# Last head group: early quantisation of the final share, dense-branch bias adds placed between mask steps on GpSimd, and a per-chunk staging buffer

A Trainium2 kernel in raw Bass, reviewed for correctness before it was run.

## The reference

~~~python
import numpy as np
import jax
import jax.numpy as jnp
def _softmax(x, axis=-1):
    return jax.nn.softmax(x, axis=axis)
def _gelu(x):
    return jax.nn.gelu(x, approximate=True)
def _silu(x):
    return jax.nn.silu(x)
def _sigmoid(x):
    return jax.nn.sigmoid(x)
def _layernorm(x, axis=-1, eps=1e-05):
    m = jnp.mean(x, axis=axis, keepdims=True)
    v = jnp.var(x, axis=axis, keepdims=True)
    return (x - m) / jnp.sqrt(v + eps)
def _scatter_add(tgt, idx, src, axis=0):
    return tgt.at[idx].add(src)
def _segment_sum(src, seg, n):
    return jax.ops.segment_sum(src, seg, n)
kernel_name = 'mk_prb_d1_jaxref_r8_747e66'
def setup_inputs(seed: int=0):
    np.random.seed(seed)
    _w = jnp.asarray
    def _L0_attn_setup():
        import jax, jax.numpy as jnp
        import numpy as np
        D_MODEL = 128
        NUM_HEADS = 16
        D_K = D_MODEL // NUM_HEADS
        BATCH, SEQ = (2, 256)
        key = jax.random.key(seed)
        k = jax.random.split(key, 5)
        std = np.sqrt(2.0 / (D_MODEL + D_MODEL)).astype(np.float32)
        return {'x': jax.random.normal(k[0], (BATCH, SEQ, D_MODEL), dtype=jnp.float32), 'WQ': jax.random.normal(k[1], (D_MODEL, D_MODEL), dtype=jnp.float32) * std, 'WK': jax.random.normal(k[2], (D_MODEL, D_MODEL), dtype=jnp.float32) * std, 'WV': jax.random.normal(k[3], (D_MODEL, D_MODEL), dtype=jnp.float32) * std, 'WO': jax.random.normal(k[4], (D_MODEL, D_MODEL), dtype=jnp.float32) * std}
    _L0_attn_in = _L0_attn_setup()
    def _L0_ffn_setup():
        import jax, jax.numpy as jnp
        import numpy as np
        FEATURES = 128
        D_IN = 128
        def fp8_gemm_optimized(x, input_scale, kernel, kernel_scale):
            s_in = input_scale[0]
            s_k = kernel_scale[0]
            x_q = (x.astype(jnp.float32) / s_in).astype(jnp.float8_e4m3fn)
            k_q = (kernel.astype(jnp.float32) / s_k).astype(jnp.float8_e4m3fn)
            y = jnp.dot(x_q.astype(jnp.float32), k_q.astype(jnp.float32), preferred_element_type=jnp.float32)
            return y * (s_in * s_k)
        key = jax.random.key(seed)
        kx, kk, kb = jax.random.split(key, 3)
        x = jax.random.normal(kx, (4, 1024, D_IN), dtype=jnp.float32)
        limit = np.sqrt(6.0 / (D_IN + FEATURES)).astype(np.float32)
        kernel = jax.random.uniform(kk, (D_IN, FEATURES), dtype=jnp.float32, minval=-limit, maxval=limit).astype(jnp.bfloat16)
        input_scale = jnp.ones((1,), dtype=jnp.float32)
        kernel_scale = jnp.ones((1,), dtype=jnp.float32)
        bias = jnp.zeros((FEATURES,), dtype=jnp.bfloat16)
        return {'x': x, 'kernel': kernel, 'input_scale': input_scale, 'kernel_scale': kernel_scale, 'bias': bias}
    _L0_ffn_in = _L0_ffn_setup()
    _d = {'L0_attn_x': _L0_attn_in['x'], 'L0_attn_WQ': _L0_attn_in['WQ'], 'L0_attn_WK': _L0_attn_in['WK'], 'L0_attn_WV': _L0_attn_in['WV'], 'L0_attn_WO': _L0_attn_in['WO'], 'L0_ffn_kernel': _L0_ffn_in['kernel'], 'L0_ffn_input_scale': _L0_ffn_in['input_scale'], 'L0_ffn_kernel_scale': _L0_ffn_in['kernel_scale'], 'L0_ffn_bias': _L0_ffn_in['bias']}
    _x0 = _d['L0_attn_x']
    _d['L0_attn_x'] = jax.random.normal(jax.random.fold_in(jax.random.key(seed), 1), (2, 1024, 128), dtype=_x0.dtype)
    del _x0
    return _d
def reference(L0_attn_x, L0_attn_WQ, L0_attn_WK, L0_attn_WV, L0_attn_WO, L0_ffn_kernel, L0_ffn_input_scale, L0_ffn_kernel_scale, L0_ffn_bias):
    def _L0_attn_ref(x, WQ, WK, WV, WO):
        import jax, jax.numpy as jnp
        import numpy as np
        D_MODEL = 128
        NUM_HEADS = 16
        D_K = D_MODEL // NUM_HEADS
        BATCH, SEQ = (2, 256)
        B, S, E = x.shape
        mask = jnp.where(jnp.triu(jnp.ones((S, S), dtype=bool), k=1), -jnp.inf, 0.0).astype(x.dtype)
        def heads(W):
            return (x @ W).reshape(B, S, NUM_HEADS, D_K).transpose(0, 2, 1, 3)
        Q, K, V = (heads(WQ), heads(WK), heads(WV))
        score = jnp.einsum('bhqd,bhkd->bhqk', Q, K) / jnp.sqrt(jnp.asarray(D_K, x.dtype))
        score = score + mask
        score = score - jnp.max(score, axis=-1, keepdims=True)
        score = jnp.exp(score)
        score = score / jnp.sum(score, axis=-1, keepdims=True)
        out = jnp.einsum('bhqk,bhkd->bhqd', score, V)
        out = out.transpose(0, 2, 1, 3).reshape(B, S, E)
        return out @ WO
    def _L0_ffn_ref(x, kernel, input_scale, kernel_scale, bias):
        import jax, jax.numpy as jnp
        import numpy as np
        FEATURES = 128
        D_IN = 128
        def fp8_gemm_optimized(x, input_scale, kernel, kernel_scale):
            s_in = input_scale[0]
            s_k = kernel_scale[0]
            x_q = (x.astype(jnp.float32) / s_in).astype(jnp.float8_e4m3fn)
            k_q = (kernel.astype(jnp.float32) / s_k).astype(jnp.float8_e4m3fn)
            y = jnp.dot(x_q.astype(jnp.float32), k_q.astype(jnp.float32), preferred_element_type=jnp.float32)
            return y * (s_in * s_k)
        dtype = jnp.bfloat16
        x = x.astype(dtype)
        orig_shape = x.shape
        x2 = x.reshape(-1, x.shape[-1])
        y = fp8_gemm_optimized(x2, input_scale, kernel, kernel_scale)
        y = y.astype(dtype) + bias
        return y.reshape(orig_shape[:-1] + (FEATURES,))
    x = L0_attn_x
    xn = _layernorm(x, axis=-1)
    x = x + _L0_attn_ref(xn, L0_attn_WQ, L0_attn_WK, L0_attn_WV, L0_attn_WO) + _L0_ffn_ref(xn, L0_ffn_kernel, L0_ffn_input_scale, L0_ffn_kernel_scale, L0_ffn_bias)
    return x
_drawn_inputs = setup_inputs
def setup_inputs(seed=0):
    import zlib
    import numpy as np
    out = dict(_drawn_inputs(seed))
    spreads = {'L0_ffn_bias': (0.0, 0.1)}
    factors = {}
    for name, (base, spread) in spreads.items():
        noise = np.random.default_rng([zlib.crc32(name.encode()), seed]).standard_normal(out[name].shape)
        drawn = base * np.exp(spread * noise) if base else spread * noise
        out[name] = jnp.asarray(drawn.astype(out[name].dtype))
    for name, factor in factors.items():
        out[name] = (out[name] * factor).astype(out[name].dtype)
    return out
~~~

## The kernel before

This version deadlocked:

~~~text
DeadlockException: Deadlock detected!
simulate(): machine quiescent with 19 timeline(s) still parked — deadlock:
  core 0 I-1161: parked on SemWait { wait: SyncWait { sync_type: semaphore, id: 155, ant_name: Some("ffn_done"), wait_mode: sem_ge_imm, wait_value: Some(1), wait_reg: None }, receive_overhead_ns: 8 }
  core 0 I-1163: parked on DeviceAcquire { device: Engine { engine: Activation, component: WAIT_STAGE }, role: OTHER, parts: DeviceParts { mask: 65535, mode: 0 } }
  core 0 I-2059: parked on SemWait { wait: SyncWait { sync_type: semaphore, id: 162, ant_name: Some("y_ready"), wait_mode: sem_ge_imm, wait_value: Some(1), wait_reg: None }, receive_overhead_ns: 7 }
  core 0 I-2061: parked on DeviceAcquire { device: Engine { engine: DVE, component: WAIT_STAGE }, role: OTHER, parts: DeviceParts { mask: 65535, mode: 0 } }
  core 0 I-3305: parked on DeviceAcquire { device: Engine { engine: PE, component: WAIT_STAGE }, role: OTHER, parts: DeviceParts { mask: 65535, mode: 0 } }
  core 0 I-3305: parked on SemWait { wait: SyncWait { sync_type: semaphore, id: 154, ant_name: Some("ffn_scaled"), wait_mode: sem_ge_imm, wait_value: Some(3), wait_reg: None }, receive_overhead_ns: 29 }
  core 0 I-3306: parked on DeviceAcquire { device: Engine { engine: PE, component: WAIT_STAGE }, role: OTHER, parts: DeviceParts { mask: 65535, mode: 0 } }
  core 0 I-3307: parked on DeviceAcquire { device: Engine { engine: PE, component: WAIT_STAGE }, role: OTHER, parts: DeviceParts { mask: 65535, mode: 0 } }
[cut]
~~~

~~~python
import concourse.bass as bass
from concourse import mybir
from contextlib import ExitStack
fp32 = mybir.dt.float32
bf16 = mybir.dt.bfloat16
fp8 = mybir.dt.float8e4
u32 = mybir.dt.uint32
ALU = mybir.AluOpType
ACT = mybir.ActivationFunctionType
AX = mybir.AxisListType
B, S, D = 2, 1024, 128
H = 16
DK = D // H
J = 4
GB = H // J
NG = B * GB
T = S // 128
C = 512
NC = S // C
TC = C // 128
NP = 3
SPLIT_ROWS = NP * NP * DK
PAD_ROWS = 96
MAX_ROWS = PAD_ROWS + NP
VW = 32
MASKED = -3.0e38
EPS = 1e-5
SCALE = float(DK) ** -0.5
BF16_ONES = 1.0019378662109375
FP8_TOP = 240.0
OVERFLOW = 7.3e35
P_RING = 6
FX = B * S // NG
FIRST = 2
S_RING = 2
A_RING = 3
UNUSED = A_RING + 1
def score_steps():
    steps = []
    for c in range(NC):
        first = TC * c
        for kb in range(first + 1):
            for pair in range(2):
                steps.append((c, [(C * n, 2 * pair + n, kb, 0, C, kb == first) for n in range(2)]))
        for pair in range(2):
            steps.append((c, [p for n in range(2) for p in (
                (C * n, 2 * pair + n, first + 1, 128, 384, True),
                (C * n + 384, 2 * pair + n, first + 3, 384, 128, True))]))
        steps.append((c, [(256 * j, j, first + 2, 256, 256, True) for j in range(J)]))
    return steps
def max_units():
    units = []
    for pair in (0, 2):
        for j in (pair, pair + 1):
            units.append((0, [(0, j, 3, 0, 4, True, None)]))
        for j in (pair, pair + 1):
            units.append((0, [(0, j, 2, 0, 3, True, None), (384, j, 0, 0, 1, True, None)]))
        units.append((0, [(256 * n, pair + n, 1, 0, 2, True, None) for n in range(2)]))
    for pair in (0, 2):
        for j in (pair, pair + 1):
            for i in range(4, 8):
                units.append((1, [(0, j, i, 0, 4, False, 0)]))
            units.append((1, [(0, j, 7, 4, 4, True, 1)]))
            units.append((1, [(0, j, 6, 4, 3, True, 1), (384, j, 4, 4, 1, True, 1)]))
        units.append((1, [(256 * n, pair + n, 5, 4, 2, True, 1) for n in range(2)]))
    return units
STEPS = score_steps()
MASKED_STEPS = [n for n, (_, pieces) in enumerate(STEPS) if pieces[0][5]]
NSTEP = len(STEPS)
UNITS = max_units()
N0 = sum(c == 0 for c, _ in UNITS)
TURN = "turn"
RING = UNITS[:N0 + 4] + [(TURN, 0)] + [*UNITS[N0 + 4:], (TURN, 1)]
RING_ADD = -len(RING) % A_RING
NR = len(RING) + RING_ADD
Q0_FREE = sum(c == 0 for c, _ in STEPS)
K0_FREE = Q0_FREE + 2 * TC
VALUES = {}
_s = 0
while _s < NSTEP:
    _n = 1 if _s + 1 == NSTEP or STEPS[_s + 1][0] != STEPS[_s][0] else 2
    VALUES[_s + _n - 1 + 2] = list(range(_s, _s + _n))
    _s += _n
O0_DONE = Q0_FREE - 1 + 2
LAST_PLACE = NSTEP + 1
PLACES = {}
for _n in range(len(RING) - 1):
    PLACES.setdefault(2 + _n * (LAST_PLACE - 2) // (len(RING) - 1), []).append(_n)
PLACES.setdefault(LAST_PLACE, []).append(len(RING) - 1)
def attention_kernel(nc, x, wq, wk, wv, wo, wf, s_in, s_k, bias, out):
    ctx = ExitStack()
    with ctx:
        def sb(name, shape, dt):
            return ctx.enter_context(nc.sbuf_tensor(name, shape, dt))
        def sem(name):
            return ctx.enter_context(nc.semaphore(name))
        parts_dram = nc.dram_tensor("parts_dram", (2, NC, NG, DK, NP, J, C), bf16, kind="Internal").ap()
        raw_dram = nc.dram_tensor("raw_dram", (NG, 128, S), fp32, kind="Internal").ap()
        xs = sb("xs", [128, B * T, D], fp32)
        xn = sb("xn", [128, B * T, D], fp32)
        stats = sb("stats", [128, B * T, 6], fp32)
        moments = sb("moments", [128, B * T, 2], fp32)
        std = sb("std", [128, B * T], fp32)
        rstd = sb("rstd", [128, B * T], fp32)
        eps = sb("eps", [128, 1], fp32)
        w_sb = sb("w_sb", [128, 4, D], fp32)
        w_qk = sb("w_qk", [128, 2, D], fp32)
        wf_sb = sb("wf_sb", [128, D], bf16)
        bias_sb = sb("bias_sb", [128, D], bf16)
        scales = sb("scales", [128, 2], fp32)
        inverse = sb("inverse", [128, 2], fp32)
        half_inverse = sb("half_inverse", [128, 2], fp32)
        scale_both = sb("scale_both", [128, 1], fp32)
        identf = sb("identf", [128, 128], fp32)
        mask_qk = sb("mask_qk", [128, C], bf16)
        xnT = sb("xnT", [128, B * S], fp32)
        parts = sb("parts", [128, 2, NP, B * S], bf16)
        rest = sb("rest", [128, 2, C], fp32)
        qk1 = sb("qk1", [128, 2, S], fp32)
        v_all = sb("v_all", [128, NG, T, 32], fp32)
        xq = sb("xq", [128, B * S], bf16)
        kq = sb("kq", [128, FX], bf16)
        f_x = sb("f_x", [128, FX], bf16)
        f_a = sb("f_a", [128, FX], fp32)
        f_b = sb("f_b", [128, FX], fp32)
        f_c = sb("f_c", [128, FX], fp32)
        f8_big = sb("f8_big", [128, FX], fp8)
        f8_small = sb("f8_small", [128, FX], fp8)
        qr = sb("qr", [128, 2, NC, J, C], bf16)
        kr = sb("kr", [128, 2, NC, J, C], bf16)
        vr = sb("vr", [128, 2, T, J, VW], fp32)
        probs = sb("probs", [128, P_RING, 2 * C], fp32)
        part_min = sb("part_min", [128, J * TC, 2], fp32)
        unused = sb("unused", [128, UNUSED, 2, C], bf16)
        neg_max = sb("neg_max", [128, NC, J * TC], fp32)
        max_rest = sb("max_rest", [J * TC, 128], fp32)
        max_parts = sb("max_parts", [J * TC, NC, NP, 128], bf16)
        raw_sb = sb("raw_sb", [128, NC, C], fp32)
        att = sb("att", [128, NC * B, C], fp32)
        sums = sb("sums", [128, NC * B, C], fp32)
        y_sb = sb("y_sb", [128, 2, TC, D], bf16)
        ffn = sb("ffn", [128, B * T, D], bf16)
        y_out = sb("y_out", [128, NC * B, TC, D], fp32)
        ps = ctx.enter_context(nc.psum_tensor("ps", [128, 8, C], fp32))
        ps_scores = ps[:, 0:4, :].rearrange("p (s b) c -> p s (b c)", s=S_RING)
        ps_max = ps[:, 4:7, :]
        ps_out = ps[:, 7, :]
        x_loaded = [sem(f"x_loaded{n}") for n in range(B * NC)]
        w_loaded = sem("w_loaded")
        f_loaded = sem("f_loaded")
        w_turned = sem("w_turned")
        consts_zero = sem("consts_zero")
        consts = sem("consts")
        rows_set = sem("rows_set")
        norm = sem("norm")
        std_ready = sem("std_ready")
        eps_set = sem("eps_set")
        xn_ready = sem("xn_ready")
        turned = sem("turned")
        xnT_ready = sem("xnT_ready")
        q_ready = sem("q_ready")
        k_ready = sem("k_ready")
        v_ready = sem("v_ready")
        hi_ready = sem("hi_ready")
        v_copied = sem("v_copied")
        qk1_ready = sem("qk1_ready")
        prep_chain = sem("prep_chain")
        part_ready = sem("part_ready")
        rest1_ready = sem("rest1_ready")
        middle_ready = sem("middle_ready")
        low_ready = sem("low_ready")
        stored = [sem(f"stored{c}") for c in range(NC)]
        row1_stored = sem("row1_stored")
        rows_loaded = [[sem(f"rows_loaded{s}{c}") for c in range(NC)] for s in range(2)]
        v_slot_ready = sem("v_slot_ready")
        scores_ready = sem("scores_ready")
        probs_ready = sem("probs_ready")
        probs_masked = sem("probs_masked")
        mask_begun = sem("mask_begun")
        max_begun = sem("max_begun")
        probs_free = sem("probs_free")
        out_ready = sem("out_ready")
        out_free = sem("out_free")
        raw_stored = [sem(f"raw_stored{c}") for c in range(NC)]
        bank_ready = sem("bank_ready")
        bank_free = sem("bank_free")
        max_ready = sem("max_ready")
        max_chain = sem("max_chain")
        max_split = sem("max_split")
        max_rows = [sem(f"max_rows{c}") for c in range(NC)]
        quantised = sem("quantised")
        ffn_ready = sem("ffn_ready")
        ffn_scaled = sem("ffn_scaled")
        ffn_done = sem("ffn_done")
        att_loaded = [sem(f"att_loaded{n}") for n in range(NC * B)]
        att_ready = sem("att_ready")
        fin_chain = sem("fin_chain")
        y_ready = sem("y_ready")
        y_used = sem("y_used")
        y_out_ready = sem("y_out_ready")
        out_stored = sem("out_stored")
        block = ctx.enter_context(nc.Block())
        x_tiles = x.rearrange("b (t p) d -> b p t d", p=128)
        out_tiles = out.rearrange("b (t p) d -> b p t d", p=128)
        NLOOP = (NG - 2) // 2
        def store_part(eng, t, b, c, p, done):
            eng.dma_start(parts_dram[t, c, b * GB:(b + 1) * GB, :, p, :, :].rearrange("g d j t -> (g d) j t"),
                          parts[:, t, p, b * S + c * C:b * S + (c + 1) * C]).then_inc(done, 16)
        @block.sync
        def _(sp):
            for n in range(B * NC):
                sp.dma_start(xs[:, n * TC:(n + 1) * TC, :], x_tiles[n // NC][:, (n % NC) * TC:(n % NC + 1) * TC, :]
                             ).then_inc(x_loaded[n], 16)
                if n == 0:
                    for m, w in enumerate((wq, wk, wv)):
                        sp.dma_start(w_sb[:, m, :], w).then_inc(w_loaded, 16)
            def load_rows(G, s, c, what):
                for r in range(NP):
                    o = NP * DK * r
                    if "q" in what:
                        sp.dma_start(qr[o:o + NP * DK, s, c, :, :],
                                     parts_dram[0, c, G].rearrange("d p j t -> (d p) j t")).then_inc(rows_loaded[s][c], 16)
                    if "k" in what:
                        sp.dma_start(kr[o:o + NP * DK, s, c, :, :].rearrange("a j t -> a (j t)"),
                                     parts_dram[1, c, G, :, r].rearrange("d j t -> d (j t)").unsqueeze(1)
                                     .broadcast_to([DK, NP, J * C])).then_inc(rows_loaded[s][c], 16)
            def store_raw(G, c, done):
                sp.wait_ge(out_free, done + 1)
                sp.dma_start(raw_dram[G, :, c * C:(c + 1) * C], raw_sb[:, c, :]).then_inc(raw_stored[c], 16)
            def store_max_rows(G, s, c):
                sp.wait_ge(max_split, NC * G + c + 1)
                for p in range(NP):
                    sp.dma_start(qr[PAD_ROWS + p:PAD_ROWS + p + 1, s, c, :, :].rearrange("a j t -> a (j t)"),
                                 max_parts[:, c, p, :]).then_inc(max_rows[c], 16)
            def group(G, s, loads, maxima):
                if loads:
                    sp.wait_ge(scores_ready, NSTEP * G + Q0_FREE)
                    load_rows(G + 2, s, 0, "q")
                store_raw(G, 0, NC * G + 1)
                if maxima:
                    store_max_rows(G + 1, 1 - s, 0)
                if loads:
                    sp.wait_ge(scores_ready, NSTEP * G + K0_FREE)
                    load_rows(G + 2, s, 0, "k")
                if maxima:
                    store_max_rows(G + 1, 1 - s, 1)
                if loads:
                    sp.wait_ge(scores_ready, NSTEP * (G + 1))
                    load_rows(G + 2, s, 1, "qk")
            def group_end(G):
                store_raw(G, 1, NC * G + 2)
            for t in range(2):
                for p in range(NP):
                    sp.wait_ge(part_ready, NP * t + p + 1)
                    store_part(sp, t, 0, 0, p, stored[0])
            sp.wait_ge(rows_set, 2)
            for c in range(NC):
                sp.wait_ge(stored[c], 16 * 2 * NP)
                load_rows(0, 0, c, "qk")
            store_max_rows(0, 0, 0)
            for c in range(NC):
                load_rows(1, 1, c, "qk")
            for t in range(2):
                for p in range(NP):
                    if p < 2:
                        sp.wait_ge((qk1_ready, middle_ready)[p], (2 * (NC - 1) + t + 1, t + 1)[p])
                    else:
                        sp.wait_ge(low_ready, t + 1)
                    for c in range(NC):
                        store_part(sp, t, 1, c, p, row1_stored)
            store_max_rows(0, 0, 1)
            sp.wait_ge(row1_stored, 16 * 2 * NP * NC)
            with sp.Fori(0, NLOOP) as it:
                for s in range(2):
                    group(2 * it + s, s, True, True)
                    group_end(2 * it + s)
            group(NG - 2, 0, False, True)
            group_end(NG - 2)
            def load_att(b, c):
                src = raw_dram[b * GB:(b + 1) * GB, :, c * C:(c + 1) * C].rearrange("g (j r) t -> (g j) r t", j=J)
                n = b * NC + c
                sp.dma_start(att[:, n, :], src[:, 0:DK, :]).then_inc(att_loaded[n], 16)
                sp.dma_start(sums[:, n, :], src[:, DK:2 * DK, :]).then_inc(att_loaded[n], 16)
            for c in range(NC):
                sp.wait_ge(raw_stored[c], 16 * (GB + 1))
                load_att(0, c)
            group(NG - 1, 1, False, False)
            sp.wait_ge(raw_stored[0], 16 * (NG + 1))
            load_att(1, 0)
            def store_out(n):
                sp.wait_ge(y_out_ready, n + 1)
                b, c = divmod(n, NC)
                sp.dma_start(out_tiles[b, :, c * TC:(c + 1) * TC, :], y_out[:, n, :, :]).then_inc(out_stored, 16)
            store_out(0)
            store_out(1)
            group_end(NG - 1)
            sp.wait_ge(raw_stored[1], 16 * (NG + 1))
            load_att(1, 1)
            store_out(2)
            store_out(3)
            sp.wait_ge(out_stored, 16 * NC * B)
        @block.gpsimd
        def _(pool):
            pool.memset(identf[:], 0.0).then_inc(consts_zero, 1)
            pool.memset(mask_qk[:], 0.0).then_inc(consts_zero, 1)
            pool.wait_ge(consts_zero, 2)
            pool.affine_select(out=identf[:], in_=identf[:], compare_op=ALU.not_equal, fill=1.0, base=0,
                               pattern=[[-1, 128]], channel_multiplier=1).then_inc(consts, 1)
            pool.affine_select(out=mask_qk[:, C - 128:], in_=mask_qk[:, C - 128:], compare_op=ALU.is_ge, fill=MASKED,
                               base=0, pattern=[[-1, 128]], channel_multiplier=1).then_inc(consts, 1)
            pool.wait_ge(consts, 2)
            pool.memset(kr[64:128].rearrange("p s c j t -> p (s c j t)").bitcast(fp32), BF16_ONES).then_inc(rows_set, 1)
            pool.wait_ge(rows_set, 1)
            pool.memset(qr[64:PAD_ROWS].rearrange("p s c j t -> p (s c j t)").bitcast(u32), 0).then_inc(rows_set, 1)
            pool.wait_ge(rows_set, 2)
            pool.memset(vr[:], 1.0).then_inc(rows_set, 1)
            for n, w in enumerate((s_in, s_k)):
                pool.dma_start(scales[:, n:n + 1], w.rearrange("(a n) -> a n", a=1).broadcast_to([128, 1])).then_inc(f_loaded, 16)
            pool.dma_start(bias_sb[:], bias.rearrange("(a n) -> a n", a=1).broadcast_to([128, D])).then_inc(f_loaded, 16)
            pool.dma_start(wf_sb[:], wf).then_inc(f_loaded, 16)
            pool.dma_start(w_sb[:, 3, :], wo).then_inc(f_loaded, 16)
            for t in range(2):
                for p in range(NP):
                    pool.wait_ge(part_ready, NC * NP + NP * t + p + 1)
                    store_part(pool, t, 0, 1, p, stored[1])
            for t in range(2):
                pool.wait_ge(qk1_ready, 2 * (NC - 1) + t + 1)
                pool.tensor_tensor(qk1[:, t, :], qk1[:, t, :], parts[:, t, 0, S:2 * S], ALU.subtract).then_inc(rest1_ready, 1)
            for t in range(2):
                pool.wait_ge(middle_ready, t + 1)
                pool.tensor_tensor(parts[:, t, 2, S:2 * S], qk1[:, t, :], parts[:, t, 1, S:2 * S], ALU.subtract
                                   ).then_inc(low_ready, 1)
            def mask_probs(G, step):
                c, pieces = STEPS[step]
                blocks = probs[:, step % P_RING, :]
                if len(pieces) == 2:
                    views = [blocks.rearrange("p (a b) -> p a b", a=2)[:, :, 0:128]]
                elif pieces[1][0] == 384:
                    views = [half.rearrange("p (a b) -> p a b", b=128)[:, 0:4:3, :] for half in (blocks[:, 0:C], blocks[:, C:2 * C])]
                else:
                    views = [blocks.rearrange("p (a b) -> p a b", a=4)[:, :, 0:128]]
                pool.wait_ge(probs_ready, NSTEP * G + step + 1)
                pool.sem_inc(mask_begun, 1)
                for view in views:
                    last = pool.affine_select(out=view, in_=view, compare_op=ALU.is_ge, fill=0.0, base=0,
                                              pattern=[[0, view.shape[1]], [1, 128]], channel_multiplier=-1)
                last.then_inc(probs_masked, 1)
            def quantise(src, dst, n):
                pool.tensor_scalar(f_a[:], src, half_inverse[:, n:n + 1], FP8_TOP, ALU.mult, ALU.min)
                pool.drain()
                pool.tensor_scalar(f_a[:], f_a[:], -FP8_TOP, None, ALU.max)
                pool.drain()
                pool.tensor_copy(f8_big[:], f_a[:], saturate=False)
                pool.drain()
                pool.tensor_copy(f_c[:], f8_big[:])
                pool.drain()
                pool.tensor_scalar(f_b[:], f_c[:], -0.5, 0.5, ALU.max, ALU.min)
                pool.drain()
                pool.tensor_tensor(f_c[:], f_c[:], f_b[:], ALU.subtract)
                pool.drain()
                pool.tensor_scalar(f_c[:], f_c[:], 2.0, None, ALU.mult)
                pool.drain()
                pool.tensor_scalar(f_a[:], src, inverse[:, n:n + 1], 1.0, ALU.mult, ALU.min)
                pool.drain()
                pool.tensor_scalar(f_a[:], f_a[:], -1.0, None, ALU.max)
                pool.drain()
                pool.tensor_copy(f8_small[:], f_a[:], saturate=False)
                pool.drain()
                pool.tensor_tensor(f_c[:], f_c[:], f8_small[:], ALU.add)
                pool.drain()
                pool.tensor_scalar(f_a[:], f_c[:], OVERFLOW, 0.0, ALU.mult, ALU.mult)
                pool.drain()
                return pool.tensor_tensor(dst, f_c[:], f_a[:], ALU.add)
            def group(G, last=False):
                for step in MASKED_STEPS:
                    if step >= FIRST:
                        mask_probs(G, step)
                    if step == Q0_FREE - 1:
                        pool.tensor_copy(f_x[:], xnT[:, bass.ts(G, FX)])
                        pool.drain()
                        done = quantise(f_x[:], xq[:, bass.ts(G, FX)], 0)
                        if last:
                            done.then_inc(quantised, 1)
                if not last:
                    for step in range(FIRST):
                        mask_probs(G + 1, step)
            pool.wait_ge(f_loaded, 16 * 5)
            pool.wait_ge(norm, NC * B + 1)
            pool.wait_ge(xnT_ready, B * NC)
            pool.tensor_copy(f_x[:, 0:D], wf_sb[:])
            pool.tensor_copy(f_x[:, D:2 * D], wf_sb[:])
            pool.drain()
            quantise(f_x[:], kq[:], 1)
            for step in range(FIRST):
                mask_probs(0, step)
            with pool.Fori(0, NLOOP) as it:
                for s in range(2):
                    group(2 * it + s)
            group(NG - 2)
            group(NG - 1, last=True)
            for n in range(B * NC):
                pool.wait_ge(ffn_scaled, n + 1)
                pool.tensor_tensor(ffn[:, n * TC:(n + 1) * TC, :], y_sb[:, n % 2, :, :],
                                   bias_sb[:, :].unsqueeze(1).broadcast_to([128, TC, D]), ALU.add).then_inc(ffn_done, 1)
        @block.scalar
        def _(act):
            def take_std(n):
                act.wait_ge(norm, n + 1)
                act.activation(std[:, n * TC:(n + 1) * TC], moments[:, n * TC:(n + 1) * TC, 1], ACT.Sqrt,
                               bias=eps[:, 0:1]).then_inc(std_ready, 1)
            def take_xnT(n):
                act.wait_ge(turned, n + 1)
                act.activation(xnT[:, n * C:(n + 1) * C], ps[:, TURN_BANKS[n], :], ACT.Copy).then_inc(xnT_ready, 1)
            def take_qk(n):
                for t, ready in enumerate((q_ready, k_ready)):
                    bank = ps[:, PREP_BANKS[n][t], :]
                    act.wait_ge(ready, n + 1)
                    hi = act.activation(parts[:, t, 0, n * C:(n + 1) * C], bank, ACT.Copy)
                    if n < NC:
                        hi.then_inc(hi_ready, 1)
                    else:
                        act.activation(qk1[:, t, (n - NC) * C:(n - NC + 1) * C], bank, ACT.Copy).then_inc(qk1_ready, 1)
            def take_v(n):
                b, c = divmod(n, NC)
                act.wait_ge(v_ready, n + 1)
                act.activation(v_all[:, b * GB:(b + 1) * GB, c * TC:(c + 1) * TC, :],
                               ps[:, PREP_BANKS[n][2], :].rearrange("p (t g e) -> p g t e", t=TC, g=GB), ACT.Copy
                               ).then_inc(v_copied, 1)
            act.wait_ge(eps_set, 1)
            take_std(0)
            act.wait_ge(w_loaded, 48)
            for n in range(2):
                act.activation(w_qk[:, n, :].rearrange("p (g d j) -> p g d j", g=GB, j=J),
                               w_sb[:, n, :].rearrange("p (g j d) -> p g d j", g=GB, j=J), ACT.Copy).then_inc(w_turned, 1)
            take_std(1)
            take_xnT(0)
            take_qk(0)
            take_xnT(1)
            take_v(0)
            take_qk(1)
            take_v(1)
            take_std(2)
            take_std(3)
            take_xnT(2)
            take_xnT(3)
            for n in (2, 3):
                take_qk(n)
                take_v(n)
            for t in range(2):
                act.wait_ge(rest1_ready, t + 1)
                act.activation(parts[:, t, 1, S:2 * S], qk1[:, t, :], ACT.Copy).then_inc(middle_ready, 1)
            def exp_step(G, n, step):
                act.wait_ge(scores_ready, n + 1)
                act.wait_ge(probs_free, n + 1)
                act.activation(probs[:, step % P_RING, :], ps_scores[:, step % S_RING, :], ACT.Exp,
                               scale=SCALE).then_inc(probs_ready, 1)
            def copy_v(G, s):
                act.activation(vr[:, s, :, :, 0:DK],
                               v_all[:, G, :, :].rearrange("p t (j d) -> p t j d", j=J), ACT.Copy).then_inc(v_slot_ready, 1)
            def copy_out(G, c):
                act.wait_ge(out_ready, NC * G + c + 1)
                act.sem_inc(probs_free, 1)
                act.wait_ge(raw_stored[c], 16 * (G + 1))
                act.activation(raw_sb[:, c, :], ps_out, ACT.Copy).then_inc(out_free, 1)
            def group(G, s, last=False):
                for step in range(2, NSTEP):
                    exp_step(G, NSTEP * G + step, step)
                    if step == 4 and not last:
                        act.wait_ge(probs_free, NSTEP * G + P_RING)
                        copy_v(G + 1, 1 - s)
                    if step == O0_DONE:
                        copy_out(G, 0)
                if not last:
                    for step in range(2):
                        exp_step(G, NSTEP * (G + 1) + step, step)
                    copy_out(G, 1)
            act.wait_ge(v_copied, 2)
            act.wait_ge(rows_set, 3)
            copy_v(0, 0)
            act.sem_inc(probs_free, P_RING)
            act.sem_inc(out_free, 1)
            act.sem_inc(raw_stored[0], 16)
            act.sem_inc(raw_stored[1], 16)
            for step in range(2):
                exp_step(0, step, step)
            with act.Fori(0, NLOOP) as it:
                for s in range(2):
                    group(2 * it + s, s)
            group(NG - 2, 0)
            for step in range(2, 7):
                exp_step(NG - 1, NSTEP * (NG - 1) + step, step)
            copy_out(NG - 1, 0)
            for step in range(7, NSTEP):
                exp_step(NG - 1, NSTEP * (NG - 1) + step, step)
                n = step - 7
                if n < B * NC:
                    act.wait_ge(ffn_ready, n + 1)
                    if n >= 2:
                        act.wait_ge(ffn_done, n - 1)
                    act.activation(y_sb[:, n % 2, :, :], ps_max[:, 0, :].rearrange("p (t d) -> p t d", d=D),
                                   ACT.Copy, scale=scale_both[:, 0:1]).then_inc(ffn_scaled, 1)
            copy_out(NG - 1, 1)
        @block.vector
        def _(dve):
            dve.memset(eps[:], EPS).then_inc(eps_set, 1)
            chain = 0
            def link(ins):
                nonlocal chain
                chain += 1
                ins.then_inc(prep_chain, 1)
                dve.wait_ge(prep_chain, chain)
            def layer_norm(n):
                dve.wait_ge(x_loaded[n], 16)
                tiles = range(n * TC, (n + 1) * TC)
                for t in tiles:
                    last = dve.bn_stats(stats[:, t, :], xs[:, t, :])
                link(last)
                for t in tiles:
                    last = dve.bn_aggr(moments[:, t, :], stats[:, t, :])
                last.then_inc(norm, 1)
                dve.wait_ge(std_ready, n + 1)
                link(dve.reciprocal(rstd[:, n * TC:(n + 1) * TC], std[:, n * TC:(n + 1) * TC]))
                for t in tiles:
                    dve.tensor_scalar(xn[:, t, :], xs[:, t, :], moments[:, t, 0:1], rstd[:, t:t + 1],
                                      ALU.subtract, ALU.mult).then_inc(xn_ready, 1)
            def split(c):
                for t in range(2):
                    bank = PREP_BANKS[c][t]
                    cols = slice(c * C, (c + 1) * C)
                    done = NC * NP * c + NP * t
                    dve.wait_ge(hi_ready, 2 * c + t + 1)
                    dve.tensor_tensor(rest[:, t, :], ps[:, bank, :], parts[:, t, 0, cols], ALU.subtract).then_inc(part_ready, 1)
                    dve.wait_ge(part_ready, done + 1)
                    dve.tensor_copy(parts[:, t, 1, cols], rest[:, t, :]).then_inc(part_ready, 1)
                    dve.wait_ge(part_ready, done + 2)
                    dve.tensor_tensor(parts[:, t, 2, cols], rest[:, t, :], parts[:, t, 1, cols], ALU.subtract).then_inc(part_ready, 1)
                    dve.wait_ge(part_ready, done + 3)
            layer_norm(0)
            layer_norm(1)
            split(0)
            split(1)
            layer_norm(2)
            layer_norm(3)
            dve.wait_ge(f_loaded, 16 * 5)
            link(dve.reciprocal(inverse[:], scales[:]))
            link(dve.tensor_scalar(half_inverse[:], inverse[:], 0.5, None, ALU.mult))
            dve.tensor_tensor(scale_both[:], scales[:, 0:1], scales[:, 1:2], ALU.mult).then_inc(norm, 1)
            CHAIN = 2 * 4 + 1
            def maxima(G):
                links = 0
                def linked(ins):
                    nonlocal links
                    links += 1
                    ins.then_inc(max_chain, 1)
                    dve.wait_ge(max_chain, CHAIN * G + links)
                for n, unit in enumerate(RING):
                    dve.wait_ge(bank_ready, NR * G + n + 1)
                    if unit[0] != TURN and unit[1][0][5]:
                        dve.sem_inc(max_begun, 1)
                    bank = ps_max[:, n % A_RING, :]
                    if unit[0] == TURN:
                        c = unit[1]
                        rows = bank[0:J * TC, 0:128]
                        if not (isinstance(G, int) and G == 0):
                            dve.wait_ge(max_rows[c], 16 * NP * G)
                        to = [max_parts[:, c, p, :] for p in range(NP)]
                        linked(dve.tensor_copy(to[0], rows))
                        ins = dve.tensor_tensor(max_rest[:], rows, to[0], ALU.subtract)
                        linked(ins)
                        dve.sem_inc(bank_free, 1 + (RING_ADD if n == len(RING) - 1 else 0))
                        linked(dve.tensor_copy(to[1], max_rest[:]))
                        linked(dve.tensor_tensor(to[2], max_rest[:], to[1], ALU.subtract))
                        dve.sem_inc(max_split, 1)
                        continue
                    for k, (col, j, i, _, blocks, diag, part) in enumerate(unit[1]):
                        src = bank[:, col:col + 128 * blocks]
                        at = j * TC + i % TC
                        to = neg_max[:, 0, at:at + 1] if part is None else part_min[:, at, part:part + 1]
                        if diag:
                            last = dve.tensor_tensor_reduce(
                                out=unused[:, n % UNUSED, k, 0:128 * blocks], in0=src,
                                in1=mask_qk[:, C - 128 * blocks:], scale=-1.0, scalar=-MASKED, op0=ALU.add,
                                op1=ALU.min, accum_out=to)
                        else:
                            last = dve.tensor_reduce(to, src, AX.X, ALU.max, negate=True)
                    last.then_inc(bank_free, 1)
                    if n == N0 - 1:
                        dve.wait_ge(bank_free, NR * G + n + 1 + A_RING)
                        dve.sem_inc(max_ready, 1)
                    if n == len(RING) - 2:
                        dve.wait_ge(bank_free, NR * G + n + 1 + A_RING)
                        linked(dve.tensor_reduce(neg_max[:, 1, :], part_min[:], AX.X, ALU.min))
                        dve.sem_inc(max_ready, 1)
            dve.sem_inc(bank_free, A_RING)
            maxima(0)
            with dve.Fori(0, NLOOP) as it:
                for s in range(2):
                    maxima(2 * it + s + 1)
            maxima(NG - 1)
            fin = 0
            def fin_link(ins):
                nonlocal fin
                fin += 1
                ins.then_inc(fin_chain, 1)
                dve.wait_ge(fin_chain, fin)
            def finish_att(n):
                dve.wait_ge(att_loaded[n], 32)
                fin_link(dve.reciprocal(sums[:, n, :], sums[:, n, :]))
                dve.tensor_tensor(att[:, n, :], att[:, n, :], sums[:, n, :], ALU.mult).then_inc(att_ready, 1)
            def finish_out(n):
                dve.wait_ge(y_ready, n + 1)
                tiles = slice(n * TC, (n + 1) * TC)
                ins = dve.tensor_tensor(y_out[:, n, :, :], ps_max[:, 1 + n % 2, :].rearrange("p (t d) -> p t d", d=D),
                                        xs[:, tiles, :], ALU.add)
                ins.then_inc(y_used, 1)
                dve.wait_ge(y_used, n + 1)
                dve.wait_ge(ffn_done, n + 1)
                dve.tensor_tensor(y_out[:, n, :, :], y_out[:, n, :, :], ffn[:, tiles, :], ALU.add).then_inc(y_out_ready, 1)
            finish_att(0)
            finish_att(1)
            finish_out(0)
            finish_out(1)
            finish_att(2)
            finish_out(2)
            finish_att(3)
            finish_out(3)
        @block.tensor
        def _(pe):
            pe.wait_ge(consts, 1)
            pe.wait_ge(w_loaded, 48)
            def turn_x(n):
                for i in range(TC):
                    pe.wait_ge(xn_ready, n * TC + i + 1)
                    last = pe.transpose(ps[:, TURN_BANKS[n], i * 128:(i + 1) * 128], xn[:, n * TC + i, :], identf[:])
                last.then_inc(turned, 1)
            def project_in(n):
                bq, bk, bv = PREP_BANKS[n]
                pe.wait_ge(xnT_ready, n + 1)
                moving = xnT[:, n * C:(n + 1) * C]
                pe.matmul(ps[:, bq, :], w_qk[:, 0, :], moving, start=True, stop=True).then_inc(q_ready, 1)
                pe.matmul(ps[:, bk, :], w_qk[:, 1, :], moving, start=True, stop=True).then_inc(k_ready, 1)
                if n >= NC:
                    pe.wait_ge(v_copied, n)
                for i in range(TC):
                    last = pe.matmul(ps[:, bv, i * 128:(i + 1) * 128], xnT[:, (n * TC + i) * 128:(n * TC + i + 1) * 128],
                                     w_sb[:, 2, :], start=True, stop=True)
                last.then_inc(v_ready, 1)
            turn_x(0)
            turn_x(1)
            pe.wait_ge(w_turned, 2)
            project_in(0)
            project_in(1)
            pe.wait_ge(v_copied, NC)
            pe.wait_ge(part_ready, 2 * NC * NP)
            turn_x(2)
            turn_x(3)
            def ring_unit(G, s, n):
                unit = RING[n]
                bank = ps_max[:, n % A_RING, :]
                if unit[0] == TURN:
                    c = unit[1]
                    pe.wait_ge(max_ready, NC * G + c + 1)
                    pe.wait_ge(bank_free, NR * G + n + 1)
                    pe.transpose(bank[0:J * TC, 0:128], neg_max[:, c, :], identf[:]).then_inc(
                        bank_ready, 1 + (RING_ADD if n == len(RING) - 1 else 0))
                    return
                c, pieces = unit
                pe.wait_ge(bank_free, NR * G + n + 1)
                for col, j, i, k0, nk, _, _ in pieces:
                    width = nk * 128
                    q0 = (i % TC) * 128
                    last = pe.matmul(bank[:, col:col + width], qr[0:PAD_ROWS, s, i // TC, j, q0:q0 + 128],
                                     kr[0:PAD_ROWS, s, k0 // TC, j, (k0 % TC) * 128:(k0 % TC) * 128 + width],
                                     start=True, stop=True)
                last.then_inc(bank_ready, 1)
            def pass_a(G, s, turn, ns):
                for n in ns:
                    if n == 0:
                        pe.wait_ge(rows_loaded[s][0], 16 * 2 * NP * (turn + 1))
                    if n == N0:
                        pe.wait_ge(rows_loaded[s][1], 16 * 2 * NP * (turn + 1))
                    ring_unit(G, s, n)
            def scores(G, s, n, step):
                c, pieces = STEPS[step]
                if step == 0 or step == Q0_FREE:
                    pe.wait_ge(max_rows[c], 16 * NP * (G + 1))
                if not (isinstance(n, int) and n < S_RING):
                    pe.wait_ge(probs_ready, n + 1 - S_RING)
                for col, j, kb, q0, width, _ in pieces:
                    to = ps_scores[:, step % S_RING, :]
                    last = pe.matmul(to[:, col:col + width],
                                     kr[0:MAX_ROWS, s, kb // TC, j, (kb % TC) * 128:(kb % TC) * 128 + 128],
                                     qr[0:MAX_ROWS, s, c, j, q0:q0 + width], start=True, stop=True)
                last.then_inc(scores_ready, 1)
            def values(G, s, place, between):
                steps = VALUES.get(place)
                if steps is None:
                    between()
                    return
                c = STEPS[steps[0]][0]
                first, final = steps[0] in (0, Q0_FREE), steps[-1] in (Q0_FREE - 1, NSTEP - 1)
                if steps[0] == 0:
                    pe.wait_ge(v_slot_ready, G + 1)
                if first:
                    pe.wait_ge(out_free, NC * G + c + 1)
                if steps[-1] in MASKED_STEPS:
                    pe.wait_ge(probs_masked, len(MASKED_STEPS) * G + MASKED_STEPS.index(steps[-1]) + 1)
                else:
                    pe.wait_ge(probs_ready, NSTEP * G + steps[-1] + 1)
                todo = sorted(((k, step, p) for step in steps for k, p in enumerate(
                    sorted(STEPS[step][1], key=lambda p: (p[2], p[1])))), key=lambda e: (e[2][2], e[2][1]))
                for m, (_, step, (col, j, kb, q0, width, _)) in enumerate(todo):
                    if m == len(todo) // 2:
                        between()
                    ins = pe.matmul(ps_out[32 * j:32 * j + 32, q0:q0 + width], vr[:, s, kb, j, :],
                                    probs[:, step % P_RING, col:col + width], start=(kb == 0), stop=(kb == TC * c + 2),
                                    skip_group_check=True)
                if final:
                    ins.then_inc(out_ready, 1)
                else:
                    ins.then_inc(probs_free, len(steps))
            def group(G, s, turn, following=True, extra=None):
                for place in range(2, NSTEP + 2):
                    if place < NSTEP:
                        scores(G, s, NSTEP * G + place, place)
                    elif following:
                        scores(G + 1, 1 - s, NSTEP * (G + 1) + place - NSTEP, place - NSTEP)
                    ns = PLACES.get(place, []) if following else []
                    last = ns[-1:] if place < LAST_PLACE else []
                    if place < LAST_PLACE:
                        pass_a(G + 1, 1 - s, turn, ns[:-1])
                    values(G, s, place, lambda: pass_a(G + 1, 1 - s, turn, last))
                    if place == LAST_PLACE:
                        pass_a(G + 1, 1 - s, turn, ns)
                    if extra:
                        extra(place)
            pass_a(0, 0, 0, range(3))
            project_in(2)
            pass_a(0, 0, 0, range(3, 9))
            pe.wait_ge(xnT_ready, B * NC)
            project_in(3)
            pass_a(0, 0, 0, range(9, len(RING)))
            pe.wait_ge(v_copied, B * NC)
            for step in range(2):
                scores(0, 0, step, step)
            with pe.Fori(0, NLOOP) as it:
                for s in range(2):
                    group(2 * it + s, s, it + s)
            group(NG - 2, 0, NG // 2 - 1)
            def dense(n):
                if n == 0:
                    pe.wait_ge(bank_free, NR * NG + A_RING)
                    pe.wait_ge(quantised, 1)
                else:
                    pe.wait_ge(ffn_scaled, n)
                for i in range(TC):
                    t = n * TC + i
                    last = pe.matmul(ps_max[:, 0, i * 128:(i + 1) * 128], xq[:, t * 128:(t + 1) * 128], kq[:, 0:D],
                                     start=True, stop=True)
                last.then_inc(ffn_ready, 1)
            def project(n):
                pe.wait_ge(att_ready, n + 1)
                if n >= 2:
                    pe.wait_ge(y_used, n - 1)
                if n == 0:
                    pe.wait_ge(f_loaded, 16 * 5)
                for i in range(TC):
                    last = pe.matmul(ps_max[:, 1 + n % 2, i * 128:(i + 1) * 128], att[:, n, i * 128:(i + 1) * 128],
                                     w_sb[:, 3, :], start=True, stop=True)
                last.then_inc(y_ready, 1)
            def last_group_extra(place):
                if 7 <= place < 7 + B * NC:
                    dense(place - 7)
                if place == 11:
                    project(0)
                if place == 13:
                    project(1)
            group(NG - 1, 1, 0, following=False, extra=last_group_extra)
            project(2)
            project(3)
PREP_BANKS = [(4, 5, 6), (7, 0, 1), (2, 3, 7), (0, 1, 7)]
TURN_BANKS = [0, 1, 0, 1]
_INS = ['L0_attn_x', 'L0_attn_WQ', 'L0_attn_WK', 'L0_attn_WV', 'L0_attn_WO', 'L0_ffn_kernel',
        'L0_ffn_input_scale', 'L0_ffn_kernel_scale', 'L0_ffn_bias']
def kernel(**inputs):
    import numpy as _np
    import concourse.bacc as _bacc
    from concourse import mybir as _mybir
    from concourse.bass_utils import run_bass_kernel_spmd as _run
    nc = _bacc.Bacc("TRN2", target_bir_lowering=False, num_devices=1)
    arrays, args = {}, []
    for name in _INS:
        a = _np.ascontiguousarray(inputs[name])
        arrays[f"in_{name}"] = a
        args.append(nc.dram_tensor(f"in_{name}", a.shape, _mybir.dt.from_np(a.dtype), kind="ExternalInput").ap())
    out = nc.dram_tensor("out", (B, S, D), fp32, kind="ExternalOutput").ap()
    attention_kernel(nc, *args, out)
    r = _run(nc, [arrays], core_ids=[0])
    return r.results[0]["out"]
~~~

## The change

The change runs the dense fp8 branch inside the last attention group without stalling the softmax pipeline. `y_sb` gets one slot per 512-token chunk, so ScalarE no longer waits for GpSimd before it scales the next chunk. GpSimd quantises the last share of the input before it enters the last group. It then does the four bias adds between that group's two runs of masked steps, where it would otherwise be idle.

~~~diff
--- before.py
+++ after.py
@@ -137,9 +137,9 @@
         max_parts = sb("max_parts", [J * TC, NC, NP, 128], bf16)
         raw_sb = sb("raw_sb", [128, NC, C], fp32)
         att = sb("att", [128, NC * B, C], fp32)
         sums = sb("sums", [128, NC * B, C], fp32)
-        y_sb = sb("y_sb", [128, 2, TC, D], bf16)
+        y_sb = sb("y_sb", [128, NC * B, TC, D], bf16)
         ffn = sb("ffn", [128, B * T, D], bf16)
         y_out = sb("y_out", [128, NC * B, TC, D], fp32)
         ps = ctx.enter_context(nc.psum_tensor("ps", [128, 8, C], fp32))
         ps_scores = ps[:, 0:4, :].rearrange("p (s b) c -> p s (b c)", s=S_RING)
@@ -370,18 +370,26 @@
                 pool.drain()
                 pool.tensor_scalar(f_a[:], f_c[:], OVERFLOW, 0.0, ALU.mult, ALU.mult)
                 pool.drain()
                 return pool.tensor_tensor(dst, f_c[:], f_a[:], ALU.add)
+            def quantise_share(n):
+                pool.tensor_copy(f_x[:], xnT[:, bass.ts(n, FX)])
+                pool.drain()
+                return quantise(f_x[:], xq[:, bass.ts(n, FX)], 0)
+            def add_bias(n):
+                pool.wait_ge(ffn_scaled, n + 1)
+                pool.tensor_tensor(ffn[:, n * TC:(n + 1) * TC, :], y_sb[:, n, :, :],
+                                   bias_sb[:, :].unsqueeze(1).broadcast_to([128, TC, D]), ALU.add).then_inc(ffn_done, 1)
             def group(G, last=False):
                 for step in MASKED_STEPS:
                     if step >= FIRST:
                         mask_probs(G, step)
                     if step == Q0_FREE - 1:
-                        pool.tensor_copy(f_x[:], xnT[:, bass.ts(G, FX)])
-                        pool.drain()
-                        done = quantise(f_x[:], xq[:, bass.ts(G, FX)], 0)
-                        if last:
-                            done.then_inc(quantised, 1)
+                        if not last:
+                            quantise_share(G)
+                        else:
+                            for n in range(B * NC):
+                                add_bias(n)
                 if not last:
                     for step in range(FIRST):
                         mask_probs(G + 1, step)
             pool.wait_ge(f_loaded, 16 * 5)
@@ -396,13 +404,10 @@
             with pool.Fori(0, NLOOP) as it:
                 for s in range(2):
                     group(2 * it + s)
             group(NG - 2)
+            quantise_share(NG - 1).then_inc(quantised, 1)
             group(NG - 1, last=True)
-            for n in range(B * NC):
-                pool.wait_ge(ffn_scaled, n + 1)
-                pool.tensor_tensor(ffn[:, n * TC:(n + 1) * TC, :], y_sb[:, n % 2, :, :],
-                                   bias_sb[:, :].unsqueeze(1).broadcast_to([128, TC, D]), ALU.add).then_inc(ffn_done, 1)
         @block.scalar
         def _(act):
             def take_std(n):
                 act.wait_ge(norm, n + 1)
@@ -494,11 +499,9 @@
                 exp_step(NG - 1, NSTEP * (NG - 1) + step, step)
                 n = step - 7
                 if n < B * NC:
                     act.wait_ge(ffn_ready, n + 1)
-                    if n >= 2:
-                        act.wait_ge(ffn_done, n - 1)
-                    act.activation(y_sb[:, n % 2, :, :], ps_max[:, 0, :].rearrange("p (t d) -> p t d", d=D),
+                    act.activation(y_sb[:, n, :, :], ps_max[:, 0, :].rearrange("p (t d) -> p t d", d=D),
                                    ACT.Copy, scale=scale_both[:, 0:1]).then_inc(ffn_scaled, 1)
             copy_out(NG - 1, 1)
         @block.vector
         def _(dve):
~~~

## The check

The check is the build for the chip, then a run in the instruction-level simulator with its race detector on. The run must end, and the outputs must be finite and agree with the reference within bounds. The ways it can end:

A. it passes
B. a data race: two accesses to the same memory (SBUF, PSUM or DRAM) that nothing orders, a PSUM bank conflict among them
C. a semaphore race: a wait that different increments can meet, or an increment or clear that is not ordered with a wait and can change what the wait sees
D. deadlock or hang: instructions wait on each other for ever, whether the build finds the cycle, the simulator stops, or the run times out
E. NaN or inf turns up in an output or on the way
F. wrong values: finite, but they differ from the reference by more than the check allows
G. a read of memory that was never written or still holds another tile's data, or an access out of bounds
H. the build refuses the kernel: no space, an operand or instruction that the hardware rules do not allow, or a check of the builder such as low-precision accumulation
I. the chip stops the program with an error

## The review, before the run

**Constants.** `NSTEP`=18, `Q0_FREE`=5, `MASKED_STEPS`=[0..4, 13..17], `NR`=39 and `P_RING`=6. Values run at places 3, 5, 6, 8, 10, 12, 14, 16, 18 and 19.

**Highest risk: the wait cycle that stopped the old version.** ScalarE waited on `ffn_done` at step 9. GpSimd signalled it only after masking step 17, which needs later exps. Both halves of that cycle are now gone.

- GpSimd: masks 0 and 1 of group 7 come at the end of `group(NG - 2)`. Then come `quantise_share(NG - 1)`, masks 2, 3, 4, the four adds, and masks 13 to 17.
- PE: `dense(0)` at place 7 needs `quantised`, which no longer sits behind any mask of steps 2 to 4. It also needs `bank_free` at 39·8+3, the exact total: 3 initially, then 36+1+2 per group.
- ScalarE: chunk n follows exp 7+n and `ffn_ready` n+1. Scores for step 7+n are issued before `dense(n)` at the same place.
- `dense(n)` waits `ffn_scaled` n, given after exp 6+n. Values at places 8 and 10 cover steps 5 to 8, which are unmasked, so PE needs nothing from GpSimd there.
- `add_bias(3)` needs `ffn_scaled` 4, after exp 10. Exp 10 needs five probabilities freed: places 3 and 5 free four, and `copy_out(NG-1, 0)` frees the fifth before step 7.
- Step 13 is masked after that. Place 16 is the first to need it, and exp 13 to 17 need frees only through place 14.

**Tail, which the old run did not complete.**

- `project(0)` and `project(1)` at places 11 and 13 need `att_ready` 1 and 2. Those loads are issued before SP enters the last group.
- SP issues `load_att(1, 0)` before `store_out(0)`, so `finish_att(2)` can proceed. `store_out(1)` needs `project(1)` and `ffn_done` 2, neither of which waits on SP's later work.
- `group_end(NG-1)` waits `out_free` 17, and 1+16 increments exist. `raw_stored` waits 144 = 16+8·16. `out_stored` waits 64 for four stores.
- `project(2)` and `project(3)` wait `y_used` 1 and 2, so DVE has left banks 5 and 6.

**Buffers.**

- `y_sb`: four slots, each written once by ScalarE and read once by GpSimd after `pool.wait_ge(ffn_scaled, n + 1)`. Nothing is reused, so dropping the `ffn_done` wait is sound.
- `ffn`: disjoint slices, read by DVE after `dve.wait_ge(ffn_done, n + 1)`. All four increments come from one engine in order.
- Bank 4: `dense(n)` waits for ScalarE's read of chunk n-1.
- `xq`: eight shares are written, by the loop, `group(NG - 2)` and the final call. Only the last signals, but the drains inside `quantise` complete earlier shares first.
- `f_x`, `f_a`, `f_c`: the drain after `tensor_copy` separates the previous share's last read of `f_a` and `f_c` from the next write. `f_x`'s readers were already drained.
- `scale_both` reaches ScalarE through `norm` 5 → GpSimd → `quantised` → PE → `ffn_ready`.

**Space.** The SBUF tensors sum to about 197,000 bytes per partition, about 2 KiB more than before. This exceeds 192 KiB, but the Trainium skill's page "SBUF — State Buffer" gives about 208 KiB usable on trn2, so it fits.

**Layout and numerics.** `att` partitions are (g, j, d), matching the rows of `wo`. Rows 8 to 15 of each 32-row block hold sums because `vr` is one outside its first `DK` columns. All `raw_dram` rows are written. The dense result is cast to bf16 before a bf16 bias add, as in the reference. Small xn differences can flip a few fp8 roundings, each a small change in one output row. The overflow product stays finite for normalised inputs.

**Build.** Apart from the extra slots and the order, the operands have the shapes and dtypes that built before.

**Least trusted place.** The least certain code is the finish path after place 10, since the old run stopped there. Its counts close exactly.

Chances: A 84%, B 4%, C 2%, D 3%, E 1%, F 4%, G 0.5%, H 1%, I 0.5%.

Forecast: A

## The result

The version passed the check.

## Why

**The earlier run decides the main question.** In the old code the waiter was ScalarE. In its last loop it ran the exp of step 9, then `act.wait_ge(ffn_done, n - 1)` with n = 2, and only later the exps of steps 10 to 17. The holder was GpSimd. It masked steps 2 to 4, quantised the last share, masked steps 13 to 17, and only then reached the adds that raise `ffn_done`. ScalarE waited for the first add, and the mask of step 13 waited for an exp that ScalarE had not reached.

The tool text agrees: one waiter on `ffn_done` at 1, and the PE instruction on `ffn_scaled` at 3, which is `dense(3)`. The printed part shows no GpSimd line, so that arm comes from the code.

**Two edits each remove an edge.** ScalarE no longer waits on `ffn_done`, and the adds now follow the mask of step 4. By the code, either edit alone would break this cycle if the other side stayed consistent; neither was run alone. `quantised` was not the blocker, since the old PE had already passed `dense(0)`.

**The new wait inside GpSimd's mask run closes.** `pool.wait_ge(ffn_scaled, n + 1)` reaches 4 at n = 3, after the exp of step 10.

- That exp needs five slots freed beyond the first six. Places 3 and 5 free four, and `copy_out(NG - 1, 0)` frees the fifth before step 7.
- PE must reach `dense(3)` at place 10. The values at places 8 and 10 use steps 5 to 8, which are unmasked.
- The first values that need a mask after the adds are at place 16.

Placing the adds before the mask of step 4 would have hung. Place 6 needs that mask, and `dense(0)` comes at place 7, behind it on PE.

**`y_sb`.** ScalarE writes `y_sb[:, n, :, :]`, GpSimd reads the same slot after `ffn_scaled`, and no slot is reused. Dropping the wait while keeping `n % 2` would have left the write of chunk 2 unordered with the read of chunk 0: `dense(2)` waits only for ScalarE.

**Bank 4.** `dense(0)` waits `bank_free` at 39·8 + 3 = 315, the full total, so VectorE has finished reading the maxima banks. Each later `dense(n)` waits `ffn_scaled` n, after ScalarE's read of the previous chunk.

**`xq`.** Only the last share signals `quantised`. Every earlier share lies before the drains of that last `quantise` in GpSimd's order. The drain in `quantise_share` also lets the earlier share's last reads of `f_a` and `f_c` finish before they are overwritten.

**Finish path.** `ffn_done` now has GpSimd's adds as its only producer and `dve.wait_ge(ffn_done, n + 1)` as its only kind of waiter. SP issues `load_att(1, 0)` before `store_out(0)`, and the closing waits match: `out_free` 17 and `out_stored` 64.

**Space and values.** `y_sb` grows by 2,048 bytes per partition, for a total of about 197,000. The build accepted it.

**Not settled.** The pass shows no margin to the numeric bounds. It does not show whether quantising earlier was necessary, or whether the new order is faster.

## On a chip

A simulator pass does not prove that GpSimd's eight cores stay ordered on silicon: the Trainium skill's page "GPSIMD Engine Reference" says consecutive Pool instructions are no barrier between them, and the code relies on `pool.drain()` inside `quantise`. Each core works on its own 16 partitions in these elementwise operations, so the code gives no cross-core read there. The fp8 casts with `saturate=False` and their rounding on a chip rest on nothing shown.

## The review in hindsight

The review forecast A, and it was right. The deciding step was tracing the new GpSimd wait against the mask schedule: "`add_bias(3)` needs `ffn_scaled` 4, after exp 10", then counting the five freed probability slots, then "Place 16 is the first to need it". That turned a wait placed inside the mask run into a finite chain.

It also covered what the removed `ffn_done` wait had protected, by noting four slots that are never reused, and it followed the finish path that the old run never completed.

One point was left thin. It says "Both halves of that cycle are now gone" without saying that, by the code, removing either edge would suffice. It notes, correctly, that `quantised` "no longer sits behind any mask of steps 2 to 4", but does not say that the old PE's wait on `ffn_scaled` at 3 shows that `quantised` had already been met. Neither point affects the forecast.

## What to carry to other kernels

When a wait is removed to break a deadlock, find what that wait protected, and check that the buffer is no longer reused or that something else orders the reuse. When work with its own wait moves earlier into an in-order engine stream, list what that engine owes the others after the new wait, and count whether the wait can be met without any of it. Then follow the code past the point where the earlier run stopped, because that run says nothing about it.
